# A change to a kernel

A Trainium2 kernel in raw Bass for eight cores. Each change is traced through the code before it is run; then its result is given, and at the end why.

## The inputs

From the reference program:

~~~python
kernel_name = 'mk_recurrent_d2_jaxref_r8_1193d6'
~~~

The reference program's inputs, by name, type and shape, before any split over the cores:

~~~text
L0_attn_x: float32 [2, 1024, 128]
L0_attn_wq: float32 [128, 128]
L0_attn_wk: float32 [128, 128]
L0_attn_wv: float32 [128, 128]
L0_attn_wo: float32 [128, 128]
L0_ffn_w_gate: float32 [352, 128]
L0_ffn_w_up: float32 [352, 128]
L0_ffn_w_down: float32 [128, 352]
L1_attn_w_qkvb: float32 [3088, 128]
L1_attn_w_o: float32 [128, 1024]
L1_attn_ln_g: float32 [128]
L1_attn_ln_b: float32 [128]
L1_ffn_Wr: float32 [128, 4]
L1_ffn_br: float32 [4]
L1_ffn_W1: float32 [4, 128, 512]
L1_ffn_b1: float32 [4, 512]
L1_ffn_W2: float32 [4, 512, 128]
L1_ffn_b2: float32 [4, 128]
~~~

## The kernel

This version passes the check below. Parts that the changes do not touch are left out, as marked.

~~~python
import concourse.bass as bass
from concourse import mybir
from contextlib import ExitStack
CORES = 8
P = 128
SEQS, SEQ, D = 2, 1024, 128
BLOCKS = SEQ // P
HALF = SEQ // 2
HB = BLOCKS // 2
CHUNKS = 4
CHUNK_TILES = [[(i, t) for i in (2 * n, 2 * n + 1) for t in range(SEQS)] for n in range(CHUNKS)]
DVE_TILES = (2, 1, 1, 0)
HEADS, DH = 16, 64
HD = HEADS * DH
FF0 = 352
BLK = 16
EXPERTS, FF1, TOPK = 4, 512, 2
FT = FF1 // P
NF = EXPERTS * FT
SMALL = HEADS + EXPERTS
NB = 3 * HD + SMALL
EPS = 1e-5
SCALE0 = float(D) ** -0.5
SCALE1 = float(DH) ** -0.5
def recurrent_d2_kernel(nc, x, w_attn0, w_gate_up, w_down, rope, w_qkvb, w_o, rows, w1, b1, w2, b2, out):
    fp32 = mybir.dt.float32
    i32 = mybir.dt.int32
    ALU = mybir.AluOpType
    ACT = mybir.ActivationFunctionType
    X_AX = mybir.AxisListType.X
    EXPONENT = 0x7F800000
    MAGIC = 1.5 * 2.0 ** 22
    ctx = ExitStack()
    with ctx:
        def sb(name, shape, dt=fp32):
            return ctx.enter_context(nc.sbuf_tensor(name, shape, dt))
        def pb(name, shape):
            return ctx.enter_context(nc.psum_tensor(name, shape, fp32))
        def sem(name):
            return ctx.enter_context(nc.semaphore(name))
        X = sb("X", [P, BLOCKS, SEQS, D])
        XN_ROPE = sb("XN_ROPE", [P, 4 * SEQ])
        XNT = sb("XNT", [P, SEQS, BLOCKS, P])
        KCS = sb("KCS", [P, 2, SEQS, SEQ])
        PRT = sb("PRT", [P, 2, SEQS, SEQ])
        XN = XN_ROPE[:, 0:2 * SEQ].rearrange("p (i t d) -> p i t d", i=BLOCKS, t=SEQS)
        ROPE = XN_ROPE[:, 2 * SEQ:4 * SEQ].rearrange("p (m s) -> p m s", m=2)
        KC, KS = KCS[:, 0, :, :], KCS[:, 1, :, :]
        PR, PT = PRT[:, 0, :, :], PRT[:, 1, :, :]
        WA = sb("WA", [P, 6, D])
        WVO = sb("WVO", [P, D])
        WGU_ALL = sb("WGU", [P, 2 * 3 * D])
        WGU = WGU_ALL[:, :].rearrange("p (n c k) -> p n c k", n=2, c=3)
        WD = sb("WD", [P, FF0])
        WGUT = sb("WGUT", [P, 2, FF0])
        WDT = sb("WDT", [P, 3, D])
        WB = sb("WB", [P, NB])
        W1 = sb("W1", [P, EXPERTS * FF1])
        WO = sb("WO", [P, HD // P, D])
        ROWS = sb("ROWS", [P, 2 * D + EXPERTS])
# ... lines 61 to 65 left out
        lower = sb("lower", [P, EXPERTS, EXPERTS])
        minus_half = sb("minus_half", [P, 4])
        table = sb("table", [P, 1])
# ... lines 69 to 73 left out
        QP = sb("QP", [P, 2, 2, SEQS, P])
        QR = sb("QR", [P, 2, SEQS, P])
        KRAW = sb("KRAW", [P, 2, SEQS, 2 * P])
        xq = sb("xq", [P, SEQS * D])
        xqT = sb("xqT", [P, SEQS, P])
        def quant_buffers(name, width):
            return [sb(f"{name}_{part}", [P, n]) for part, n in
                    (("amax", width // BLK), ("scale", width // BLK), ("twice", width // BLK), ("inv", width // BLK), ("exp", width))]
# ... lines 82 to 90 left out
        AT = sb("AT", [P, SEQS, P])
# ... lines 92 to 100 left out
        rstd1 = sb("rstd1", [P, SEQS])
        x1n = sb("x1n", [P, SEQS, D])
        x1T = sb("x1T", [P, SEQS, P])
        sm = sb("sm", [P, SEQS, SMALL])
        tb = sb("tb", [P, SEQS, HEADS])
        sig = sb("sig", [P, SEQS, HEADS])
        lg = sb("lg", [P, SEQS, EXPERTS])
        lmax = sb("lmax", [P, SEQS])
        ls = sb("ls", [P, SEQS, EXPERTS])
        lexp = sb("lexp", [P, SEQS, EXPERTS])
        gt = sb("gt", [P, SEQS, EXPERTS, EXPERTS])
        eq = sb("eq", [P, SEQS, EXPERTS, EXPERTS])
        rank = sb("rank", [P, SEQS, EXPERTS])
# ... lines 114 to 116 left out
        EX = XN_ROPE[:, :].rearrange("p (n c) -> p n c", n=4)
        F = KCS[:, :, :, :].rearrange("p m t s -> p (m t) s")
        PD = PRT[:, :, :, :].rearrange("p m t s -> p (m t) s")
        fs = sb("fs", [P, 4, HEADS])
        rs = sb("rs", [P, 4, HEADS])
        rr = sb("rr", [P, 4, HEADS])
        dots = sb("dots", [P, 4, HEADS])
        nd = sb("nd", [P, 4, HEADS])
        zz = sb("zz", [P, 3, HEADS])
        rz = sb("rz", [P, 3, HEADS])
        cc = sb("cc", [P, 10, HEADS])
        OX = sb("OX", [P, HD])
        OV = WB[:, 0:2 * HD].rearrange("p (t c) -> p t c", t=SEQS)
        OT = XNT
        hT = sb("hT", [P, 4, SEQS * P])
        HT_SLOTS = [hT[:, k, :] for k in range(4)] + [KRAW[:, k // 2, k % 2, :] for k in range(4)]
# ... lines 133 to 142 left out
        R0 = pb("R0", [P, 1024])
        R1 = pb("R1", [P, 1024])
        HH = pb("HH", [P, 1024])
        YY = pb("YY", [P, 1024])
        XT_SLOTS = (R0[:, 0:512], R0[:, 512:1024], R1[:, 0:512], R1[:, 512:1024])
        K_SLOTS = (HH[:, 512:1024], YY[:, 0:512], R0[:, 0:512], R0[:, 512:1024])
        S_SLOTS = (R1, HH)
        HQ_SLOTS = (YY[:, 512:1024], R0[:, 512:1024])
        GU_SLOTS = (YY, R0)
        QK_SLOTS = (R1, R0, HH, R1)
        V_SLOTS = (YY, R0)
        DOWN = (YY[:, 0:D], HH[:, 512:512 + D])
        X1T_SLOTS = (R0[:, 0:P], HH[:, 2 * P:3 * P])
        SM = R0[:, 768:768 + SEQS * SMALL]
        H = [HH[:, 0:256], HH[:, 512:768], R1[:, 0:256], R1[:, 512:768]] + [HH[:, f % 2 * 512:f % 2 * 512 + 256] for f in range(4, NF)]
        Y = [R1[:, k * 256:(k + 1) * 256] for k in range(EXPERTS)]
        OT_SLOTS = (HH, YY)
        WO_SLOTS = (R0[:, 0:D], R0[:, 512:512 + D])
# ... lines 161 to 164 left out
        wo_in, b2_in, rows_in = sem("wo_in"), sem("b2_in"), sem("rows_in")
        ident_zeroed, const_ready = sem("ident_zeroed"), sem("const_ready")
        dve_step = sem("dve_step")
# ... lines 168 to 183 left out
        hqT_done, hqT_copied, down_done, down_tanh = sem("hqT_done"), sem("hqT_copied"), sem("down_done"), sem("down_tanh")
        x1_ready, var1_ready, rstd1_ready, x1n_ready = sem("x1_ready"), sem("var1_ready"), sem("rstd1_ready"), sem("x1n_ready")
        x1T_done, x1T_ready = sem("x1T_done"), sem("x1T_ready")
        small_done, small_copied, beta_tanh = sem("small_done"), sem("small_copied"), sem("beta_tanh")
        logits_ready, lexp_ready, gates_ready = sem("logits_ready"), sem("lexp_ready"), sem("gates_ready")
        qk_done, qk_relu, qk_exp, feat_ready = sem("qk_done"), sem("qk_relu"), sem("qk_exp"), sem("feat_ready")
        prod_ready = sem("prod_ready")
        v_done = sem("v_done")
        o0_ready, v1_read, o1_ready = sem("o0_ready"), sem("v1_read"), sem("o1_ready")
# ... lines 193 to 199 left out
        def by_head(ap):
            return ap.rearrange("p (h d) -> p h d", d=DH)
        def by_seq(ap):
            return ap.rearrange("p (t k) -> p t k", t=SEQS)
        def flat(ap):
            return ap.rearrange("p t d -> p (t d)")
        @block.sync
        def _(sp):
# ... lines 208 to 211 left out
            sp.dma_start(WD[:, :], w_down).then_inc(wd_in, 16)
            sp.dma_start(WB[:, :], w_qkvb).then_inc(wb_in, 16)
            sp.dma_start(W1[:, :].rearrange("p (e f) -> p e f", e=EXPERTS), w1.rearrange("e d f -> d e f")).then_inc(w1_in, 16)
            sp.dma_start(ROWS[:, :], rows).then_inc(rows_in, 16)
            sp.dma_start(B1[:, :], b1).then_inc(b1_in, 16)
            sp.dma_start(B2[:, :], b2).then_inc(b2_in, 16)
# ... lines 218 to 224 left out
        def _(pool):
            gp = nc.gpsimd
            gp.memset(ident[:, :], 0.0).then_inc(ident_zeroed, 1)
            gp.memset(minus_half[:, :], -0.5).then_inc(const_ready, 1)
            gp.memset(lower[:, :, :], 0.0).then_inc(const_ready, 1)
            pool.wait_ge(ident_zeroed, 1)
            gp.affine_select(out=ident[:, :], in_=ident[:, :], compare_op=ALU.not_equal, fill=1.0, base=0,
                             pattern=[[-1, P]], channel_multiplier=1).then_inc(const_ready, 1)
            pool.wait_ge(const_ready, 3)
            for e in range(1, EXPERTS):
                gp.memset(lower[:, e, 0:e], 1.0).then_inc(const_ready, 1)
            def chunk_rstd(n):
                cols = slice(4 * n, 4 * n + 4)
                pool.wait_ge(var_ready, n + 1)
                gp.tensor_tensor(rstd[:, cols], ve[:, cols], minus_half[:, :], ALU.pow).then_inc(rstd_ready, 1)
            for n in range(CHUNKS):
                chunk_rstd(n)
            def fp4_scaled(w, q, b, inv_ready, mult):
                pool.wait_ge(inv_ready, 1)
                blocked = w.rearrange("p (n k) -> p n k", k=BLK)
                gp.tensor_tensor(blocked, blocked, q[3][:, b].unsqueeze(2).broadcast_to([P, b.stop - b.start, BLK]),
                                 ALU.mult).then_inc(mult, 1)
            def fp4_rounded(w, q, b, exp_ready, step, done):
                blocked = w.rearrange("p (n k) -> p n k", k=BLK)
                e = q[4][:, b.start * BLK:b.stop * BLK]
                pool.wait_ge(exp_ready, 1)
                gp.tensor_tensor(w, w, e, ALU.add).then_inc(step, 1)
                pool.wait_ge(step, 1)
                gp.tensor_tensor(w, w, e, ALU.subtract).then_inc(step, 1)
                pool.wait_ge(step, 2)
                gp.tensor_tensor(blocked, blocked, q[1][:, b].unsqueeze(2).broadcast_to([P, b.stop - b.start, BLK]),
                                 ALU.mult).then_inc(done, 1)
# ... lines 257 to 261 left out
            def sine(n):
                cols = slice(2 * n * P, 2 * n * P + 2 * P)
                pool.wait_ge(k_copied, n + 1)
                pool.wait_ge(rope_in[0], 16)
                gp.tensor_tensor(KS[:, :, cols], KRAW[:, n, :, :], ROPE[:, 1, cols].unsqueeze(1).broadcast_to([P, SEQS, 2 * P]),
                                 ALU.mult).then_inc(ks_ready, 1)
# ... lines 268 to 276 left out
            def product(n, f0, f1):
                pool.wait_ge(feat_ready, max(f0, f1) + 1)
                gp.tensor_tensor(PD[:, n, :], F[:, f0, :], F[:, f1, :], ALU.mult).then_inc(prod_ready, 1)
# ... lines 280 to 283 left out
            def rstd_out(t):
                pool.wait_ge(var2_ready, t + 1)
                gp.tensor_tensor(rstd2[:, t:t + 1], ve2[:, t:t + 1], minus_half[:, 0:1], ALU.pow).then_inc(rstd2_ready, 1)
# ... lines 287 to 289 left out
        def _(act):
# ... lines 291 to 297 left out
            def normalise(n):
                act.wait_ge(nmr_ready, n + 1)
                for i, t in CHUNK_TILES[n][DVE_TILES[n]:]:
                    col = 2 * i + t
                    sc.activation(XN[:, i, t, :], X[:, i, t, :], ACT.Identity, bias=nmr[:, col:col + 1],
                                  scale=rstd[:, col:col + 1]).then_inc(xn_act, 1)
            def copy_xnT(n):
                act.wait_ge(xnT_done, n + 1)
                sc.activation(XNT[:, :, 2 * n:2 * n + 2, :], XT_SLOTS[n].rearrange("p (t i k) -> p t i k", t=SEQS, i=2),
                              ACT.Copy).then_inc(xnT_ready, 1)
            def copy_keys(n):
                act.wait_ge(k_done, n + 1)
                sc.activation(KRAW[:, n, :, :], by_seq(K_SLOTS[n]), ACT.Copy).then_inc(k_copied, 1)
# ... lines 311 to 327 left out
            def gate(t):
                act.wait_ge(gu_done, t + 1)
                sc.activation(tg[:, t, :], GU_SLOTS[t][:, 0:FF0], ACT.Tanh, scale=0.5).then_inc(gate_tanh, 1)
            def exp_scores(t, h):
                act.wait_ge(nmax_ready, t + 1)
                sc.activation(PR[:, t, h * HALF:h * HALF + HALF], S_SLOTS[t][:, h * 512:h * 512 + 512], ACT.Exp,
                              bias=nmax[:, t:t + 1], scale=SCALE0, accum_out=rsum[:, t, h:h + 1]).then_inc(p_ready, 1)
            def copy_pT(t):
                act.wait_ge(pT_done, 2 * t + 1)
                sc.activation(PT[:, t, 0:HALF], S_SLOTS[t][:, 0:512], ACT.Copy).then_inc(pT_copied, 1)
            def copy_at(t):
                act.wait_ge(at_done, t + 1)
                sc.activation(AT[:, t, :], S_SLOTS[t][:, 0:P], ACT.Copy).then_inc(at_copied, 1)
            def copy_pT1(t):
                act.wait_ge(pT_done, 2 * t + 2)
                sc.activation(PT[:, t, HALF:SEQ], S_SLOTS[t][:, 512:1024], ACT.Copy).then_inc(pT_copied, 1)
            gate(0)
            gate(1)
            def copy_hidden(t):
                act.wait_ge(hqT_done, t + 1)
                sc.activation(hqT[:, 0:2, t, :], HQ_SLOTS[t][:, 0:2 * P].rearrange("p (c k) -> p c k", c=2), ACT.Copy).then_inc(hqT_copied, 1)
                sc.activation(hqT[0:96, 2, t, :], HQ_SLOTS[t][0:96, 2 * P:3 * P], ACT.Copy).then_inc(hqT_copied, 1)
            def tanh_down(t):
                act.wait_ge(down_done, t + 1)
                sc.activation(td[:, t, :], DOWN[t], ACT.Tanh, scale=0.5).then_inc(down_tanh, 1)
            def copy_x1T(t):
                act.wait_ge(x1T_done, t + 1)
                sc.activation(x1T[:, t, :], X1T_SLOTS[t], ACT.Copy).then_inc(x1T_ready, 1)
            exp_scores(0, 0)
            exp_scores(0, 1)
            copy_pT(0)
            copy_pT1(0)
            act.wait_ge(wdT_done, 1)
            sc.activation(WDT[:, 0:2, :].rearrange("p c d -> p (c d)"), YY[:, D:3 * D], ACT.Copy).then_inc(wdT_copied, 1)
            sc.activation(WDT[0:96, 2, :], YY[0:96, 3 * D:4 * D], ACT.Copy).then_inc(wdT_copied, 1)
            exp_scores(1, 0)
            exp_scores(1, 1)
# ... lines 365 to 373 left out
            def relu(n):
                act.wait_ge(qk_done, n + 1)
                sc.activation(EX[:, n, :], QK_SLOTS[n][:, :], ACT.Relu, scale=-1.0).then_inc(qk_relu, 1)
            def exp(n):
                act.wait_ge(qk_relu, n + 1)
                sc.activation(EX[:, n, :], EX[:, n, :], ACT.Exp, scale=-1.0).then_inc(qk_exp, 1)
            relu(0)
            exp(0)
# ... lines 382 to 384 left out
            relu(2)
            exp(2)
            act.wait_ge(small_done, 1)
            sc.activation(sm[:, :, :].rearrange("p t c -> p (t c)"), SM, ACT.Copy).then_inc(small_copied, 1)
            relu(3)
            act.wait_ge(small_copied, 1)
            sc.activation(tb[:, :, :], sm[:, :, 0:HEADS], ACT.Tanh, scale=0.5).then_inc(beta_tanh, 1)
            exp(3)
            act.wait_ge(logits_ready, 1)
            sc.activation(lexp[:, :, :], ls[:, :, :], ACT.Exp).then_inc(lexp_ready, 1)
            sc.activation(table[:, :], minus_half[:, 0:1], ACT.Gelu)
            act.wait_ge(b1_in, 16)
            def copy_oT(t, half):
                act.wait_ge(oT_done, 2 * t + half + 1)
                sc.activation(OT[:, t, 4 * half:4 * half + 4, :].rearrange("p c k -> p (c k)"),
                              OT_SLOTS[t][:, half * 512:half * 512 + 512], ACT.Copy).then_inc(oT_copied, 1)
            for f in range(NF):
                act.wait_ge(mlp1_done, f + 1)
                if f >= 8:
                    act.wait_ge(mlp2_done, f // FT - 1)
                sc.activation(HT_SLOTS[f % 8], H[f], ACT.Gelu, bias=B1[:, f:f + 1]).then_inc(hT_ready, 1)
            act.wait_ge(gwT_done, 1)
            sc.activation(gwT[:, :, :], by_seq(HH[0:EXPERTS, 0:256]), ACT.Copy).then_inc(gwT_copied, 1)
            act.wait_ge(bias_done, 1)
            sc.activation(mo[:, 1, :, :], by_seq(HH[:, 512:768]), ACT.Copy).then_inc(bias_copied, 1)
            for t in range(SEQS):
                for half in range(2):
                    copy_oT(t, half)
            act.wait_ge(moe_summed, 1)
            sc.activation(tm[:, :, :], mo[:, 1, :, :], ACT.Tanh).then_inc(moe_tanh, 1)
        @block.vector
        def _(dve):
            v = nc.vector
            steps = [0]
            def mark(ins):
                steps[0] += 1
                ins.then_inc(dve_step, 1)
                return steps[0]
            def need(step):
                dve.wait_ge(dve_step, step)
            def link(ins):
                need(mark(ins))
            def blocks(ap):
                return ap.rearrange("p (n k) -> p n k", k=BLK)
            def one_statistic(col):
                return v.bn_stats(st[:, col, :], X[:, col // 2, col % 2, :])
            def statistics(n):
                dve.wait_ge(x_in[n], 16)
                for col in range(4 * n, 4 * n + 4):
                    last = one_statistic(col)
                return mark(last)
            def moments(n, step):
                need(step)
                for col in range(4 * n, 4 * n + 4):
                    last = v.bn_aggr(mv[:, col, :], st[:, col, :])
                link(last)
                v.tensor_scalar(ve[:, 4 * n:4 * n + 4], mv[:, 4 * n:4 * n + 4, 1], EPS, None, ALU.add).then_inc(var_ready, 1)
            def normalise(n):
                dve.wait_ge(rstd_ready, n + 1)
                cols = slice(4 * n, 4 * n + 4)
                v.scalar_tensor_tensor(nmr[:, cols], mv[:, cols, 0], -1.0, rstd[:, cols], ALU.mult, ALU.mult).then_inc(nmr_ready, 1)
                for i, t in CHUNK_TILES[n][:DVE_TILES[n]]:
                    col = 2 * i + t
                    v.tensor_scalar(XN[:, i, t, :], X[:, i, t, :], mv[:, col, 0:1], rstd[:, col:col + 1],
                                    ALU.subtract, ALU.mult).then_inc(xn_dve, 1)
            def block_max(q, src, b):
                return v.tensor_reduce(q[0][:, b], blocks(src), axis=X_AX, op=ALU.max, apply_absolute_value=True)
            def block_scale(q, b):
                return v.tensor_scalar(q[1][:, b], q[0][:, b], 1.0 / 6.0, 1e-12, ALU.mult, ALU.max)
            def block_inverse(q, b):
                return v.reciprocal(q[3][:, b], q[1][:, b])
            def times(q, part, dst, src, b):
                n = b.stop - b.start
                return v.tensor_tensor(blocks(dst), blocks(src), q[part][:, b].unsqueeze(2).broadcast_to([P, n, BLK]), ALU.mult)
            def exponent(q, src, e):
                return v.tensor_scalar(q[4][:, e].bitcast(i32), src.bitcast(i32), EXPONENT, None, ALU.bitwise_and)
            def magic(q, e):
                return v.tensor_scalar(q[4][:, e], q[4][:, e], 1.0, MAGIC, ALU.max, ALU.mult)
            def round_up(q, a, e):
                return v.tensor_tensor(a, a, q[4][:, e], ALU.add)
            def round_off(q, a, e):
                return v.tensor_tensor(a, a, q[4][:, e], ALU.subtract)
# ... lines 467 to 503 left out
            Q = HH[:, 0:512].rearrange("p (m t k) -> p m t k", m=2, t=SEQS)
# ... lines 505 to 523 left out
            def chunk(n):
                return slice(2 * n * P, 2 * n * P + 2 * P)
            def of_chunk(n, source, table, dst):
                dve.wait_ge(k_copied if n < 2 else k_done, n + 1)
                dve.wait_ge(rope_in[n // 2], 16)
                v.tensor_tensor(dst[:, :, chunk(n)], source, ROPE[:, table, chunk(n)].unsqueeze(1).broadcast_to([P, SEQS, 2 * P]),
                                ALU.mult).then_inc(kc_ready, 1)
            def cosine(n):
                of_chunk(n, KRAW[:, n, :, :] if n < 2 else by_seq(K_SLOTS[n]), 0, KC)
            def sine(n):
                of_chunk(n, by_seq(K_SLOTS[n]), 1, KS)
# ... lines 535 to 565 left out
            def half_max(t, h):
                dve.wait_ge(scores_done, 2 * h + t + 1)
                return mark(v.tensor_reduce(smax[:, t, h:h + 1], S_SLOTS[t][:, h * 512:h * 512 + 512], axis=X_AX, op=ALU.max))
            def row_max(t, step):
                need(step)
                v.tensor_scalar(nmax[:, t:t + 1], smax[:, t, 0:1], smax[:, t, 1:2], -SCALE0, ALU.max, ALU.mult).then_inc(nmax_ready, 1)
# ... lines 572 to 577 left out
            def silu(t):
                dve.wait_ge(gate_tanh, t + 1)
                return mark(v.scalar_tensor_tensor(sg[:, t, :], tg[:, t, :], 1.0, GU_SLOTS[t][:, 0:FF0], ALU.add, ALU.mult))
            def times_up(t):
                v.tensor_tensor(sg[:, t, :], sg[:, t, :], GU_SLOTS[t][:, 512:512 + FF0], ALU.mult).then_inc(h_read, 1)
            nb = FF0 // BLK
            b, e = [slice(t * nb, t * nb + nb) for t in range(SEQS)], [slice(t * FF0, t * FF0 + FF0) for t in range(SEQS)]
            def half_scales(t):
                ins = v.tensor_scalar(q_h[2][:, b[t]], q_h[0][:, b[t]], 1.0 / 6.0, 2e-12, ALU.mult, ALU.max)
                step = mark(ins)
                v.tensor_scalar(q_h[1][:, b[t]], q_h[0][:, b[t]], 0.5 / 6.0, 1e-12, ALU.mult, ALU.max)
                return step
            def half_inverse(t):
                return v.reciprocal(q_h[3][:, b[t]], q_h[2][:, b[t]])
# ... lines 592 to 625 left out
            def ffn_gated(t):
                dve.wait_ge(down_tanh, t + 1)
                return mark(v.scalar_tensor_tensor(g0[:, t, :], td[:, t, :], 1.0, DOWN[t], ALU.add, ALU.mult))
            def attention_gated(t):
                dve.wait_ge(s_done, t + 1)
                return mark(v.scalar_tensor_tensor(g0[:, t, :], S_SLOTS[t][:, P:2 * P], rinv[:, t:t + 1], g0[:, t, :], ALU.mult, ALU.mult))
            def residual(t):
                v.scalar_tensor_tensor(x1[:, t, :], g0[:, t, :], 0.5, X[:, 0, t, :], ALU.mult, ALU.add).then_inc(x1_ready, 1)
            def variance(t):
                dve.wait_ge(x1_ready, t + 1)
                link(v.bn_stats(st1[:, t, :], x1[:, t, :]))
                link(v.bn_aggr(mv1[:, t, :], st1[:, t, :]))
                v.tensor_scalar(ve1[:, t:t + 1], mv1[:, t, 1:2], EPS, None, ALU.add).then_inc(var1_ready, 1)
            def normalise1(t):
                dve.wait_ge(rstd1_ready, t + 1)
                v.tensor_scalar(x1n[:, t, :], x1[:, t, :], mv1[:, t, 0:1], rstd1[:, t:t + 1], ALU.subtract,
                                ALU.mult).then_inc(x1n_ready, 1)
# ... lines 643 to 668 left out
            def features(n):
                dve.wait_ge(qk_exp, n + 1)
                v.scalar_tensor_tensor(F[:, n, :], QK_SLOTS[n][:, :], 0.0, EX[:, n, :], ALU.max, ALU.add).then_inc(feat_ready, 1)
            def sum_features(n):
                dve.wait_ge(feat_ready, n + 1)
                return mark(v.tensor_reduce(fs[:, n, :], by_head(F[:, n, :]), axis=X_AX, op=ALU.add))
            def dot(n, k):
                dve.wait_ge(prod_ready, k)
                return mark(v.tensor_reduce(dots[:, n, :], by_head(PD[:, n, :]), axis=X_AX, op=ALU.add))
            def weigh(dst, values, coef):
                return v.tensor_tensor(by_head(dst), by_head(values),
                                       cc[:, coef, :].unsqueeze(2).broadcast_to([P, HEADS, DH]), ALU.mult)
            features(0)
            s0 = sum_features(0)
            features(1)
            s1 = sum_features(1)
            features(2)
            dve.wait_ge(small_copied, 1)
            dve.wait_ge(rows_in, 16)
            link(v.tensor_tensor(lg[:, :, :], sm[:, :, HEADS:SMALL],
                                 ROWS[:, 2 * D:].unsqueeze(1).broadcast_to([P, SEQS, EXPERTS]), ALU.add))
            link(v.tensor_reduce(lmax[:, :], lg[:, :, :], axis=X_AX, op=ALU.max))
            v.tensor_tensor(ls[:, :, :], lg[:, :, :], lmax[:, :].unsqueeze(2).broadcast_to([P, SEQS, EXPERTS]),
                            ALU.subtract).then_inc(logits_ready, 1)
            full = [P, SEQS, EXPERTS, EXPERTS]
            other = lg[:, :, :].unsqueeze(2).broadcast_to(full)
            theirs = lg[:, :, :].unsqueeze(3).broadcast_to(full)
            dve.wait_ge(const_ready, 6)
            v.tensor_tensor(gt[:, :, :, :], other, theirs, ALU.is_gt)
            link(v.tensor_tensor(eq[:, :, :, :], other, theirs, ALU.is_equal))
            link(v.tensor_tensor(eq[:, :, :, :], eq[:, :, :, :], lower[:, :, :].unsqueeze(1).broadcast_to(full), ALU.mult))
            k = mark(v.tensor_tensor(gt[:, :, :, :], gt[:, :, :, :], eq[:, :, :, :], ALU.add))
            features(3)
            need(k)
            k = mark(v.tensor_reduce(rank[:, :, :], gt[:, :, :, :], axis=X_AX, op=ALU.add))
            s2 = sum_features(2)
            s3 = sum_features(3)
            need(s3)
            ks = mark(v.reciprocal(rs[:, :, :], fs[:, :, :]))
            d0 = dot(0, 1)
            d1 = dot(1, 2)
            d3 = dot(3, 3)
            dve.wait_ge(beta_tanh, 1)
            kb = mark(v.tensor_scalar(sig[:, :, :], tb[:, :, :], 0.5, 0.5, ALU.mult, ALU.add))
            need(ks)
            v.tensor_tensor(rr[:, 1:3, :], rs[:, 1:3, :], rs[:, 2:4, :], ALU.mult)
            v.tensor_tensor(rr[:, 0, :], rs[:, 0, :], rs[:, 1, :], ALU.mult)
            ks = mark(v.tensor_tensor(rr[:, 3, :], rs[:, 1, :], rs[:, 3, :], ALU.mult))
            dve.wait_ge(lexp_ready, 1)
            need(k)
            k = mark(v.scalar_tensor_tensor(wsel[:, :, :], rank[:, :, :], float(TOPK), lexp[:, :, :], ALU.is_lt, ALU.mult))
            need(ks)
            ks = mark(v.tensor_tensor(nd[:, 0:2, :], dots[:, 0:2, :], rr[:, 0:2, :], ALU.mult))
            need(k)
            k = mark(v.tensor_reduce(wsum[:, :], wsel[:, :, :], axis=X_AX, op=ALU.add))
            need(ks)
            ks = mark(v.tensor_scalar(zz[:, 0, :], nd[:, 0, :], EPS, None, ALU.add))
            need(k)
            k = mark(v.reciprocal(wsum[:, :], wsum[:, :]))
            need(ks)
            ks = mark(v.reciprocal(rz[:, 0, :], zz[:, 0, :]))
            need(k)
            v.scalar_tensor_tensor(gw[:, :, :], wsel[:, :, :], 0.5, wsum[:, :].unsqueeze(2).broadcast_to([P, SEQS, EXPERTS]),
                                   ALU.mult, ALU.mult).then_inc(gates_ready, 1)
            need(ks)
            link(v.scalar_tensor_tensor(cc[:, 9, :], sig[:, 0, :], SCALE1 / (1 + EPS), rz[:, 0, :], ALU.mult, ALU.mult))
            d2 = dot(2, 4)
            ks = mark(v.tensor_tensor(cc[:, 0, :], cc[:, 9, :], nd[:, 0, :], ALU.mult))
            need(d2)
            k = mark(v.tensor_tensor(nd[:, 2:4, :], dots[:, 2:4, :], rr[:, 2:4, :], ALU.mult))
            need(ks)
            dve.wait_ge(v_done, 1)
            weigh(OV[:, 0, :], V_SLOTS[0][:, :], 0).then_inc(o0_ready, 1)
            need(k)
            k = mark(v.tensor_scalar(zz[:, 1, :], nd[:, 3, :], EPS, None, ALU.add))
            d1 = mark(v.scalar_tensor_tensor(zz[:, 2, :], nd[:, 1, :], EPS, nd[:, 2, :], ALU.add, ALU.add))
            v.tensor_tensor(cc[:, 4, :], sig[:, 1, :], nd[:, 2, :], ALU.mult)
            need(d1)
            k = mark(v.reciprocal(rz[:, 1:3, :], zz[:, 1:3, :]))
            need(k)
            k = mark(v.tensor_tensor(cc[:, 3, :], nd[:, 3, :], rz[:, 1, :], ALU.mult))
            v.scalar_tensor_tensor(cc[:, 8, :], sig[:, 0, :], SCALE1 / (1 + EPS), rz[:, 2, :], ALU.mult, ALU.mult)
            need(k)
            k = mark(v.tensor_tensor(cc[:, 5, :], cc[:, 4, :], cc[:, 3, :], ALU.mult))
            need(k)
            d1 = mark(v.scalar_tensor_tensor(cc[:, 1, :], cc[:, 5, :], SCALE1, rz[:, 2, :], ALU.mult, ALU.mult))
            k = mark(v.tensor_tensor(cc[:, 6, :], cc[:, 5, :], cc[:, 3, :], ALU.mult))
            need(d1)
            dve.wait_ge(v_done, 2)
            weigh(OV[:, 1, :], V_SLOTS[1][:, :], 1).then_inc(v1_read, 1)
            need(k)
            link(v.tensor_tensor(cc[:, 7, :], nd[:, 1, :], cc[:, 6, :], ALU.subtract))
            link(v.tensor_tensor(cc[:, 2, :], cc[:, 7, :], cc[:, 8, :], ALU.mult))
            k = mark(weigh(OX[:, :], V_SLOTS[0][:, :], 2))
            need(k)
            dve.wait_ge(v1_read, 1)
            for half in range(2):
                cols = slice(half * 512, half * 512 + 512)
                v.tensor_tensor(OV[:, 1, cols], OV[:, 1, cols], OX[:, cols], ALU.add).then_inc(o1_ready, 1)
            def weigh_expert(ex):
                for t in range(SEQS):
                    y = Y[ex][:, t * D:(t + 1) * D]
                    ins = v.scalar_tensor_tensor(mo[:, ex % 2, t, :], y, gw[:, t, ex:ex + 1], mo[:, (ex + 1) % 2, t, :],
                                                 ALU.mult, ALU.add)
                return ins
            dve.wait_ge(gates_ready, 1)
            dve.wait_ge(bias_copied, 1)
            for ex in range(EXPERTS):
# ... lines 777 to 779 left out
                else:
                    weigh_expert(ex).then_inc(moe_summed, 1)
            def attended(t):
                dve.wait_ge(wo_done, t + 1)
                return mark(v.tensor_tensor(y1[:, t, :], WO_SLOTS[t], x1n[:, t, :], ALU.add))
            def statistic2(t):
                return mark(v.bn_stats(st2[:, t, :], y1[:, t, :]))
            def moments2(t):
                return mark(v.bn_aggr(mv2[:, t, :], st2[:, t, :]))
            def variance2(t):
                v.tensor_scalar(ve2[:, t:t + 1], mv2[:, t, 1:2], EPS, None, ALU.add).then_inc(var2_ready, 1)
            def centred(t):
                return mark(v.scalar_tensor_tensor(yn[:, t, :], y1[:, t, :], mv2[:, t, 0:1], gscale[:, t, :], ALU.subtract, ALU.mult))
            def result(t):
                dve.wait_ge(rstd2_ready, t + 1)
                v.scalar_tensor_tensor(OUT[:, t, :], yn[:, t, :], rstd2[:, t:t + 1], gbias[:, t, :], ALU.mult, ALU.add).then_inc(out_ready, 1)
            need(attended(0))
            need(statistic2(0))
            need(moments2(0))
            variance2(0)
            dve.wait_ge(moe_tanh, 1)
            link(v.scalar_tensor_tensor(gm[:, :, :], tm[:, :, :], 1.0, mo[:, 1, :, :], ALU.add, ALU.mult))
            kg = mark(v.tensor_tensor(gscale[:, :, :], gm[:, :, :], ROWS[:, 0:D].unsqueeze(1).broadcast_to([P, SEQS, D]), ALU.mult))
            kb = mark(v.tensor_tensor(gbias[:, :, :], gm[:, :, :], ROWS[:, D:2 * D].unsqueeze(1).broadcast_to([P, SEQS, D]), ALU.mult))
            ky = attended(1)
            need(kg)
            kc = centred(0)
            need(ky)
            ky = statistic2(1)
            need(kb)
            kb = mark(v.tensor_tensor(gbias[:, :, :], gbias[:, :, :], x1[:, :, :], ALU.add))
            need(ky)
            need(moments2(1))
            variance2(1)
            need(kc)
            need(kb)
            result(0)
            need(centred(1))
            result(1)
        @block.tensor
        def _(pe):
            mm = nc.tensor.matmul
            tr = nc.tensor.transpose
            pe.wait_ge(const_ready, 3)
            for _ in range(22):
                tr(YY[:, 512:512 + P], ident[:, :], ident[:, :])
            def transpose_xn(n):
                for tile in range(4):
                    i, t = tile // 2, tile % 2
                    before = sum(DVE_TILES[:n])
                    if tile < DVE_TILES[n]:
                        pe.wait_ge(xn_dve, before + tile + 1)
                    else:
                        pe.wait_ge(xn_act, 4 * n - before + tile - DVE_TILES[n] + 1)
                    last = tr(XT_SLOTS[n][:, (2 * t + i) * P:(2 * t + i + 1) * P], XN[:, 2 * n + i, t, :], ident[:, :])
                last.then_inc(xnT_done, 1)
            def keys(n):
                pe.wait_ge(xnT_ready, n + 1)
                mm(K_SLOTS[n], WA[:, 2, :], XNT[:, :, 2 * n:2 * n + 2, :], start=True, stop=True).then_inc(k_done, 1)
            transpose_xn(0)
            pe.wait_ge(wa_in, 16)
# ... lines 841 to 845 left out
            transpose_xn(1)
            mm(YY[:, 896:1024], WA[:, 4, :], WA[:, 5, :], start=True, stop=True).then_inc(wvo_done, 1)
            keys(1)
            transpose_xn(2)
# ... lines 850 to 857 left out
            def scores(h, t):
                pe.wait_ge(qr_ready, 2)
                pe.wait_ge(kc_ready, (2, 6)[h])
                if h == 0:
                    pe.wait_ge(ks_ready, 2)
                cols = slice(h * HALF, h * HALF + HALF)
                mm(S_SLOTS[t][:, h * 512:h * 512 + 512], QR[:, 0, t, :], KC[:, t, cols], start=True, stop=False)
                mm(S_SLOTS[t][:, h * 512:h * 512 + 512], QR[:, 1, t, :], KS[:, t, cols], start=False, stop=True).then_inc(scores_done, 1)
            def transpose_gate_up(n):
                pe.wait_ge((wgate_quant, wup_quant)[n], 1)
                for c in range(3):
                    w = min(P, FF0 - c * P)
                    last = tr(YY[:, n * 512 + c * P:n * 512 + c * P + w], WGU[0:w, n, c, :], ident[0:w, 0:w])
                last.then_inc(wguT_done, 1)
            def gate_up(t):
                for n in range(2):
                    last = mm(GU_SLOTS[t][:, n * 512:n * 512 + FF0], xqT[:, t, :], WGUT[:, n, :], start=True, stop=True)
                last.then_inc(gu_done, 1)
# ... lines 876 to 885 left out
            def transpose_p(t, h):
                pe.wait_ge(p_ready, 2 * t + h + 1)
                for i in range(HB):
                    last = tr(S_SLOTS[t][:, h * 512 + i * P:h * 512 + (i + 1) * P],
                              PR[:, t, h * HALF + i * P:h * HALF + (i + 1) * P], ident[:, :])
                last.then_inc(pT_done, 1)
            def attend(t):
                for i in range(BLOCKS):
                    if i % HB == 0:
                        pe.wait_ge(pT_copied, 2 * t + i // HB + 1)
                    last = mm(S_SLOTS[t][:, 0:P], XN[:, i, t, :], PT[:, t, i * P:(i + 1) * P], start=i == 0, stop=i == BLOCKS - 1)
                last.then_inc(at_done, 1)
            def attention_out(t):
                pe.wait_ge(at_copied, t + 1)
                mm(S_SLOTS[t][:, P:2 * P], AT[:, t, :], WVO[:, :], start=True, stop=True).then_inc(s_done, 1)
            def transpose_hidden(t):
                pe.wait_ge(hq_ready, t + 1)
                for n in range(3):
                    w = min(P, FF0 - n * P)
                    last = tr(HQ_SLOTS[t][0:w, n * P:(n + 1) * P], sg[:, t, n * P:n * P + w], ident[:, :])
                last.then_inc(hqT_done, 1)
            def down(t):
                pe.wait_ge(hqT_copied, 2 * t + 2)
                for n in range(3):
                    w = min(P, FF0 - n * P)
                    last = mm(DOWN[t], hqT[0:w, n, t, :], WDT[0:w, n, :], start=n == 0, stop=n == 2)
                last.then_inc(down_done, 1)
            def transpose_x1n(t):
                pe.wait_ge(x1n_ready, t + 1)
                tr(X1T_SLOTS[t], x1n[:, t, :], ident[:, :]).then_inc(x1T_done, 1)
            def transpose_w_down():
                pe.wait_ge(wd_quant, 1)
                pe.wait_ge(h_read, 1)
                for c in range(3):
                    w = min(P, FF0 - c * P)
                    last = tr(YY[0:w, (c + 1) * D:(c + 2) * D], WD[:, c * P:c * P + w], ident[:, :])
                last.then_inc(wdT_done, 1)
            def project(t, col, R, m):
                return mm(R[:, m * 512:m * 512 + 512], x1T[:, t, :], WB[:, col + m * 512:col + m * 512 + 512], start=True, stop=True)
# ... lines 925 to 943 left out
            project(0, HD, QK_SLOTS[1], 0)
            project(0, HD, QK_SLOTS[1], 1).then_inc(qk_done, 1)
            def values(t, half):
                return project(t, 2 * HD, V_SLOTS[t], half)
            values(0, 0)
            transpose_x1n(1)
            values(0, 1).then_inc(v_done, 1)
            pe.wait_ge(x1T_ready, 2)
            project(1, 0, QK_SLOTS[2], 0)
            project(1, 0, QK_SLOTS[2], 1).then_inc(qk_done, 1)
            pe.wait_ge(feat_ready, 1)
            project(1, HD, QK_SLOTS[3], 0)
            project(1, HD, QK_SLOTS[3], 1).then_inc(qk_done, 1)
            pe.wait_ge(feat_ready, 2)
            for t in range(SEQS):
                last = mm(SM[:, t * SMALL:(t + 1) * SMALL], x1T[:, t, :], WB[:, 3 * HD:], start=True, stop=True)
            last.then_inc(small_done, 1)
            values(1, 0)
            pe.wait_ge(small_copied, 1)
            values(1, 1).then_inc(v_done, 1)
            def mlp1(f):
                if f < 4:
                    pe.wait_ge(feat_ready, (3, 3, 4, 4)[f])
                else:
                    pe.wait_ge(hT_ready, f - 3 if f < 6 else f - 1)
                mm(H[f], W1[:, f * P:(f + 1) * P], x1T[:, :, :].rearrange("p t k -> p (t k)"),
                   start=True, stop=True).then_inc(mlp1_done, 1)
            def mlp2(ex, quarter):
                t, half = quarter // 2, quarter % 2
                y = Y[ex][:, t * D:(t + 1) * D]
                first = ex * FT + half * FT // 2
                for f in range(first, first + FT // 2):
                    pe.wait_ge(hT_ready, max(f + 1, 4))
                    last = mm(y, HT_SLOTS[f % 8][:, t * P:(t + 1) * P], W2[:, f, :], start=f == ex * FT, stop=f == (ex + 1) * FT - 1)
                if quarter == 3:
                    last.then_inc(mlp2_done, 1)
            def moe(f0, f1):
                for f in range(f0, f1):
                    if f < NF:
                        mlp1(f)
                    if f > FT:
                        mlp2((f - FT - 1) // FT, (f - FT - 1) % FT)
            def transpose_heads(t):
                for n in range(HD // P):
                    if t == 0:
                        pe.wait_ge(o0_ready, 1)
                    else:
                        pe.wait_ge(o1_ready, n // 4 + 1)
                    last = tr(OT_SLOTS[t][:, n * P:(n + 1) * P], OV[:, t, n * P:(n + 1) * P], ident[:, :])
                    if n % 4 == 3:
                        last.then_inc(oT_done, 1)
            def heads_out(t):
                pe.wait_ge(oT_copied, 2 * t + 2)
                for n in range(HD // P):
                    last = mm(WO_SLOTS[t], OT[:, t, n, :], WO[:, n, :], start=n == 0, stop=n == HD // P - 1)
                last.then_inc(wo_done, 1)
# ... lines 1000 to 1022 left out
def kernel(**inputs):
# ... lines 1024 to 1048 left out
    for core in range(CORES):
# ... lines 1050 to 1053 left out
    args = [nc.dram_tensor(f"in_{name}", maps[0][f"in_{name}"].shape, mybir.dt.from_np(maps[0][f"in_{name}"].dtype),
                           kind="ExternalInput").ap() for name in order]
    args.append(nc.dram_tensor("out_dram", (P, SEQS, D), mybir.dt.float32, kind="ExternalOutput").ap())
# ... lines 1057 to 1061 left out
~~~

## The check

Each version is built for the chip and then run in the instruction-level simulator with its race detector on. The run must end, and the outputs must be finite and agree with the reference within bounds. A version can fail by a data race, a semaphore race, a deadlock, NaN or inf, wrong values, a read of memory that it has not written, or a refusal by the build. The simulator fills memory that was never written with NaN and refuses most reads of bytes that still belong to an earlier tile. The race detector takes semaphore waits and drains, with what follows from them, as order. Queue order serves between TensorE's matmuls and transposes, except in the row-tile case below; on another engine it does not order a compute instruction's write after an earlier compute instruction's read, whatever the distance. It also counts as data races, when nothing orders them, two engines on one PSUM bank and 32-partition quadrant, reads included; two matmuls from different row tiles of one tiling mode into one bank and quadrant; and two Pool instructions in which different Q7 cores both read or both write the same 16 partitions, the cores being counted from each operand's start partition. A wait on an engine's compute instruction covers its earlier compute instructions. Most reads of SBUF or PSUM bytes last written under another tensor's name are refused, padding included.

## Change 1, to the kernel above

~~~diff
--- before.py
+++ after.py
@@ -101,12 +101,10 @@
         rstd1 = sb("rstd1", [P, SEQS])
         x1n = sb("x1n", [P, SEQS, D])
         x1T = sb("x1T", [P, SEQS, P])
-        sm = sb("sm", [P, SEQS, SMALL])
         tb = sb("tb", [P, SEQS, HEADS])
         sig = sb("sig", [P, SEQS, HEADS])
-        lg = sb("lg", [P, SEQS, EXPERTS])
-        lmax = sb("lmax", [P, SEQS])
-        ls = sb("ls", [P, SEQS, EXPERTS])
+        nlg = sb("nlg", [P, SEQS, EXPERTS])
+        nlmax = sb("nlmax", [P, SEQS])
         lexp = sb("lexp", [P, SEQS, EXPERTS])
         gt = sb("gt", [P, SEQS, EXPERTS, EXPERTS])
         eq = sb("eq", [P, SEQS, EXPERTS, EXPERTS])
@@ -153,7 +151,7 @@
         V_SLOTS = (YY, R0)
         DOWN = (YY[:, 0:D], HH[:, 512:512 + D])
         X1T_SLOTS = (R0[:, 0:P], HH[:, 2 * P:3 * P])
-        SM = R0[:, 768:768 + SEQS * SMALL]
+        SM = R0[:, 768:768 + SEQS * SMALL].rearrange("p (t c) -> p t c", t=SEQS)
         H = [HH[:, 0:256], HH[:, 512:768], R1[:, 0:256], R1[:, 512:768]] + [HH[:, f % 2 * 512:f % 2 * 512 + 256] for f in range(4, NF)]
         Y = [R1[:, k * 256:(k + 1) * 256] for k in range(EXPERTS)]
         OT_SLOTS = (HH, YY)
@@ -184,7 +182,7 @@
         hqT_done, hqT_copied, down_done, down_tanh = sem("hqT_done"), sem("hqT_copied"), sem("down_done"), sem("down_tanh")
         x1_ready, var1_ready, rstd1_ready, x1n_ready = sem("x1_ready"), sem("var1_ready"), sem("rstd1_ready"), sem("x1n_ready")
         x1T_done, x1T_ready = sem("x1T_done"), sem("x1T_ready")
-        small_done, small_copied, beta_tanh = sem("small_done"), sem("small_copied"), sem("beta_tanh")
+        small_done, beta_tanh, logits_read = sem("small_done"), sem("beta_tanh"), sem("logits_read")
         logits_ready, lexp_ready, gates_ready = sem("logits_ready"), sem("lexp_ready"), sem("gates_ready")
         qk_done, qk_relu, qk_exp, feat_ready = sem("qk_done"), sem("qk_relu"), sem("qk_exp"), sem("feat_ready")
         prod_ready = sem("prod_ready")
@@ -385,14 +383,12 @@
             relu(2)
             exp(2)
             act.wait_ge(small_done, 1)
-            sc.activation(sm[:, :, :].rearrange("p t c -> p (t c)"), SM, ACT.Copy).then_inc(small_copied, 1)
+            sc.activation(tb[:, :, :], SM[:, :, 0:HEADS], ACT.Tanh, scale=0.5).then_inc(beta_tanh, 1)
             relu(3)
-            act.wait_ge(small_copied, 1)
-            sc.activation(tb[:, :, :], sm[:, :, 0:HEADS], ACT.Tanh, scale=0.5).then_inc(beta_tanh, 1)
             exp(3)
             act.wait_ge(logits_ready, 1)
-            sc.activation(lexp[:, :, :], ls[:, :, :], ACT.Exp).then_inc(lexp_ready, 1)
-            sc.activation(table[:, :], minus_half[:, 0:1], ACT.Gelu)
+            for t in range(SEQS):
+                sc.activation(lexp[:, t, :], nlg[:, t, :], ACT.Exp, bias=nlmax[:, t:t + 1], scale=-1.0).then_inc(lexp_ready, 1)
             act.wait_ge(b1_in, 16)
             def copy_oT(t, half):
                 act.wait_ge(oT_done, 2 * t + half + 1)
@@ -682,25 +678,18 @@
             s0 = sum_features(0)
             features(1)
             s1 = sum_features(1)
+            dve.wait_ge(small_done, 1)
+            dve.wait_ge(beta_tanh, 1)
+            dve.wait_ge(rows_in, 16)
+            v.scalar_tensor_tensor(nlg[:, :, :], SM[:, :, HEADS:SMALL], -1.0, ROWS[:, 2 * D:].unsqueeze(1).broadcast_to([P, SEQS, EXPERTS]),
+                                   ALU.mult, ALU.subtract).then_inc(logits_read, 1)
+            dve.wait_ge(logits_read, 1)
+            v.tensor_reduce(nlmax[:, :], nlg[:, :, :], axis=X_AX, op=ALU.min).then_inc(logits_ready, 1)
             features(2)
-            dve.wait_ge(small_copied, 1)
-            dve.wait_ge(rows_in, 16)
-            link(v.tensor_tensor(lg[:, :, :], sm[:, :, HEADS:SMALL],
-                                 ROWS[:, 2 * D:].unsqueeze(1).broadcast_to([P, SEQS, EXPERTS]), ALU.add))
-            link(v.tensor_reduce(lmax[:, :], lg[:, :, :], axis=X_AX, op=ALU.max))
-            v.tensor_tensor(ls[:, :, :], lg[:, :, :], lmax[:, :].unsqueeze(2).broadcast_to([P, SEQS, EXPERTS]),
-                            ALU.subtract).then_inc(logits_ready, 1)
             full = [P, SEQS, EXPERTS, EXPERTS]
-            other = lg[:, :, :].unsqueeze(2).broadcast_to(full)
-            theirs = lg[:, :, :].unsqueeze(3).broadcast_to(full)
-            dve.wait_ge(const_ready, 6)
-            v.tensor_tensor(gt[:, :, :, :], other, theirs, ALU.is_gt)
-            link(v.tensor_tensor(eq[:, :, :, :], other, theirs, ALU.is_equal))
-            link(v.tensor_tensor(eq[:, :, :, :], eq[:, :, :, :], lower[:, :, :].unsqueeze(1).broadcast_to(full), ALU.mult))
-            k = mark(v.tensor_tensor(gt[:, :, :, :], gt[:, :, :, :], eq[:, :, :, :], ALU.add))
+            other = nlg[:, :, :].unsqueeze(2).broadcast_to(full)
+            theirs = nlg[:, :, :].unsqueeze(3).broadcast_to(full)
             features(3)
-            need(k)
-            k = mark(v.tensor_reduce(rank[:, :, :], gt[:, :, :, :], axis=X_AX, op=ALU.add))
             s2 = sum_features(2)
             s3 = sum_features(3)
             need(s3)
@@ -708,58 +697,61 @@
             d0 = dot(0, 1)
             d1 = dot(1, 2)
             d3 = dot(3, 3)
-            dve.wait_ge(beta_tanh, 1)
-            kb = mark(v.tensor_scalar(sig[:, :, :], tb[:, :, :], 0.5, 0.5, ALU.mult, ALU.add))
             need(ks)
             v.tensor_tensor(rr[:, 1:3, :], rs[:, 1:3, :], rs[:, 2:4, :], ALU.mult)
             v.tensor_tensor(rr[:, 0, :], rs[:, 0, :], rs[:, 1, :], ALU.mult)
             ks = mark(v.tensor_tensor(rr[:, 3, :], rs[:, 1, :], rs[:, 3, :], ALU.mult))
-            dve.wait_ge(lexp_ready, 1)
-            need(k)
+            dve.wait_ge(beta_tanh, 1)
+            kb = mark(v.tensor_scalar(sig[:, :, :], tb[:, :, :], 0.5, 0.5, ALU.mult, ALU.add))
+            d2 = dot(2, 4)
+            dve.wait_ge(const_ready, 6)
+            v.tensor_tensor(gt[:, :, :, :], other, theirs, ALU.is_lt)
+            k = mark(v.tensor_tensor(eq[:, :, :, :], other, theirs, ALU.is_equal))
+            need(d2)
+            kn = mark(v.tensor_tensor(nd[:, :, :], dots[:, :, :], rr[:, :, :], ALU.mult))
+            need(k)
+            k = mark(v.tensor_tensor(eq[:, :, :, :], eq[:, :, :, :], lower[:, :, :].unsqueeze(1).broadcast_to(full), ALU.mult))
+            need(kn)
+            v.tensor_scalar(zz[:, 0, :], nd[:, 0, :], EPS, None, ALU.add)
+            v.tensor_scalar(zz[:, 1, :], nd[:, 3, :], EPS, None, ALU.add)
+            kz = mark(v.scalar_tensor_tensor(zz[:, 2, :], nd[:, 1, :], EPS, nd[:, 2, :], ALU.add, ALU.add))
+            need(k)
+            k = mark(v.tensor_tensor(gt[:, :, :, :], gt[:, :, :, :], eq[:, :, :, :], ALU.add))
+            need(kz)
+            kz = mark(v.reciprocal(rz[:, :, :], zz[:, :, :]))
+            need(k)
+            k = mark(v.tensor_reduce(rank[:, :, :], gt[:, :, :, :], axis=X_AX, op=ALU.add))
+            k4 = mark(v.tensor_tensor(cc[:, 4, :], sig[:, 1, :], nd[:, 2, :], ALU.mult))
+            need(kz)
+            k9 = mark(v.scalar_tensor_tensor(cc[:, 9, :], sig[:, 0, :], SCALE1 / (1 + EPS), rz[:, 0, :], ALU.mult, ALU.mult))
+            k3 = mark(v.tensor_tensor(cc[:, 3, :], nd[:, 3, :], rz[:, 1, :], ALU.mult))
+            k8 = mark(v.scalar_tensor_tensor(cc[:, 8, :], sig[:, 0, :], SCALE1 / (1 + EPS), rz[:, 2, :], ALU.mult, ALU.mult))
+            need(k9)
+            k0 = mark(v.tensor_tensor(cc[:, 0, :], cc[:, 9, :], nd[:, 0, :], ALU.mult))
+            need(k3)
+            k5 = mark(v.tensor_tensor(cc[:, 5, :], cc[:, 4, :], cc[:, 3, :], ALU.mult))
+            need(k0)
+            dve.wait_ge(v_done, 1)
+            weigh(OV[:, 0, :], V_SLOTS[0][:, :], 0).then_inc(o0_ready, 1)
+            dve.wait_ge(lexp_ready, 2)
             k = mark(v.scalar_tensor_tensor(wsel[:, :, :], rank[:, :, :], float(TOPK), lexp[:, :, :], ALU.is_lt, ALU.mult))
-            need(ks)
-            ks = mark(v.tensor_tensor(nd[:, 0:2, :], dots[:, 0:2, :], rr[:, 0:2, :], ALU.mult))
+            k1 = mark(v.scalar_tensor_tensor(cc[:, 1, :], cc[:, 5, :], SCALE1, rz[:, 2, :], ALU.mult, ALU.mult))
+            k6 = mark(v.tensor_tensor(cc[:, 6, :], cc[:, 5, :], cc[:, 3, :], ALU.mult))
             need(k)
             k = mark(v.tensor_reduce(wsum[:, :], wsel[:, :, :], axis=X_AX, op=ALU.add))
-            need(ks)
-            ks = mark(v.tensor_scalar(zz[:, 0, :], nd[:, 0, :], EPS, None, ALU.add))
+            need(k6)
+            k7 = mark(v.tensor_tensor(cc[:, 7, :], nd[:, 1, :], cc[:, 6, :], ALU.subtract))
             need(k)
             k = mark(v.reciprocal(wsum[:, :], wsum[:, :]))
-            need(ks)
-            ks = mark(v.reciprocal(rz[:, 0, :], zz[:, 0, :]))
+            need(k7)
+            k2 = mark(v.tensor_tensor(cc[:, 2, :], cc[:, 7, :], cc[:, 8, :], ALU.mult))
             need(k)
             v.scalar_tensor_tensor(gw[:, :, :], wsel[:, :, :], 0.5, wsum[:, :].unsqueeze(2).broadcast_to([P, SEQS, EXPERTS]),
                                    ALU.mult, ALU.mult).then_inc(gates_ready, 1)
-            need(ks)
-            link(v.scalar_tensor_tensor(cc[:, 9, :], sig[:, 0, :], SCALE1 / (1 + EPS), rz[:, 0, :], ALU.mult, ALU.mult))
-            d2 = dot(2, 4)
-            ks = mark(v.tensor_tensor(cc[:, 0, :], cc[:, 9, :], nd[:, 0, :], ALU.mult))
-            need(d2)
-            k = mark(v.tensor_tensor(nd[:, 2:4, :], dots[:, 2:4, :], rr[:, 2:4, :], ALU.mult))
-            need(ks)
-            dve.wait_ge(v_done, 1)
-            weigh(OV[:, 0, :], V_SLOTS[0][:, :], 0).then_inc(o0_ready, 1)
-            need(k)
-            k = mark(v.tensor_scalar(zz[:, 1, :], nd[:, 3, :], EPS, None, ALU.add))
-            d1 = mark(v.scalar_tensor_tensor(zz[:, 2, :], nd[:, 1, :], EPS, nd[:, 2, :], ALU.add, ALU.add))
-            v.tensor_tensor(cc[:, 4, :], sig[:, 1, :], nd[:, 2, :], ALU.mult)
-            need(d1)
-            k = mark(v.reciprocal(rz[:, 1:3, :], zz[:, 1:3, :]))
-            need(k)
-            k = mark(v.tensor_tensor(cc[:, 3, :], nd[:, 3, :], rz[:, 1, :], ALU.mult))
-            v.scalar_tensor_tensor(cc[:, 8, :], sig[:, 0, :], SCALE1 / (1 + EPS), rz[:, 2, :], ALU.mult, ALU.mult)
-            need(k)
-            k = mark(v.tensor_tensor(cc[:, 5, :], cc[:, 4, :], cc[:, 3, :], ALU.mult))
-            need(k)
-            d1 = mark(v.scalar_tensor_tensor(cc[:, 1, :], cc[:, 5, :], SCALE1, rz[:, 2, :], ALU.mult, ALU.mult))
-            k = mark(v.tensor_tensor(cc[:, 6, :], cc[:, 5, :], cc[:, 3, :], ALU.mult))
-            need(d1)
+            need(k2)
+            k = mark(weigh(OX[:, :], V_SLOTS[0][:, :], 2))
             dve.wait_ge(v_done, 2)
             weigh(OV[:, 1, :], V_SLOTS[1][:, :], 1).then_inc(v1_read, 1)
-            need(k)
-            link(v.tensor_tensor(cc[:, 7, :], nd[:, 1, :], cc[:, 6, :], ALU.subtract))
-            link(v.tensor_tensor(cc[:, 2, :], cc[:, 7, :], cc[:, 8, :], ALU.mult))
-            k = mark(weigh(OX[:, :], V_SLOTS[0][:, :], 2))
             need(k)
             dve.wait_ge(v1_read, 1)
             for half in range(2):
@@ -793,27 +785,28 @@
             def result(t):
                 dve.wait_ge(rstd2_ready, t + 1)
                 v.scalar_tensor_tensor(OUT[:, t, :], yn[:, t, :], rstd2[:, t:t + 1], gbias[:, t, :], ALU.mult, ALU.add).then_inc(out_ready, 1)
-            need(attended(0))
-            need(statistic2(0))
-            need(moments2(0))
-            variance2(0)
             dve.wait_ge(moe_tanh, 1)
             link(v.scalar_tensor_tensor(gm[:, :, :], tm[:, :, :], 1.0, mo[:, 1, :, :], ALU.add, ALU.mult))
             kg = mark(v.tensor_tensor(gscale[:, :, :], gm[:, :, :], ROWS[:, 0:D].unsqueeze(1).broadcast_to([P, SEQS, D]), ALU.mult))
             kb = mark(v.tensor_tensor(gbias[:, :, :], gm[:, :, :], ROWS[:, D:2 * D].unsqueeze(1).broadcast_to([P, SEQS, D]), ALU.mult))
-            ky = attended(1)
-            need(kg)
-            kc = centred(0)
-            need(ky)
-            ky = statistic2(1)
+            ky = attended(0)
             need(kb)
             kb = mark(v.tensor_tensor(gbias[:, :, :], gbias[:, :, :], x1[:, :, :], ALU.add))
             need(ky)
-            need(moments2(1))
-            variance2(1)
+            need(statistic2(0))
+            need(moments2(0))
+            variance2(0)
+            need(kg)
+            kc = centred(0)
+            ky = attended(1)
+            need(ky)
+            ky = statistic2(1)
             need(kc)
             need(kb)
             result(0)
+            need(ky)
+            need(moments2(1))
+            variance2(1)
             need(centred(1))
             result(1)
         @block.tensor
@@ -956,10 +949,10 @@
             project(1, HD, QK_SLOTS[3], 1).then_inc(qk_done, 1)
             pe.wait_ge(feat_ready, 2)
             for t in range(SEQS):
-                last = mm(SM[:, t * SMALL:(t + 1) * SMALL], x1T[:, t, :], WB[:, 3 * HD:], start=True, stop=True)
+                last = mm(SM[:, t, :], x1T[:, t, :], WB[:, 3 * HD:], start=True, stop=True)
             last.then_inc(small_done, 1)
             values(1, 0)
-            pe.wait_ge(small_copied, 1)
+            pe.wait_ge(logits_read, 1)
             values(1, 1).then_inc(v_done, 1)
             def mlp1(f):
                 if f < 4:
~~~

### Trace

1. The diff, hunk by hunk.
 - Buffers: `sm`, `lg`, `lmax`, `ls` go; `nlg` [P,2,4] and `nlmax` [P,2] come.
 - `SM` becomes a 3-D view of R0 columns 768 to 807, in R0's second bank.
 - Semaphores: `small_copied` goes, `logits_read` comes.
 - ACT: the copy of SM goes; tanh reads SM directly; the exp of logits becomes two activations with `bias=nlmax`, `scale=-1.0`; the Gelu table warm-up goes.
 - DVE: logits are computed before `features(2)`, negated; rank work moves later; the `nd`, `zz`, `rz`, `cc` chain is reordered and interleaved with the gates.
 - DVE tail: attended, statistics and gate work are reordered.
 - PE: the small matmul writes `SM[:, t, :]`; `values(1, 1)` waits for `logits_read`.

2. Can PE, ACT and DVE meet in R0's second bank? PE writes SM after `feat_ready` 2, so `features(1)` has read R0. ACT's tanh waits `small_done` 1. DVE waits `small_done` 1 and then `beta_tanh` 1, so it starts after ACT's read. PE then does `values(1, 0)` in R0's first bank, and `pe.wait_ge(logits_read, 1)` stands before `values(1, 1)` writes columns 512 to 1023. The increment sits on the SM-reading instruction itself, and that instruction follows ACT's read through `beta_tanh`. Closed.

3. Does the earlier DVE wait make a cycle? `beta_tanh` needs `small_done`, which needs PE past `feat_ready` 2; features 0 and 1 precede the new wait. ACT must pass `relu(2)` and `exp(2)` first, which need `qk_done` 3 and not `features(2)`. After tanh, `relu(3)` needs `qk_done` 4, issued by PE before the small matmul. No printed cycle. ACT's `logits_ready` comes from DVE before `features(2)`, so that wait is met too.

4. Are the negated logits the same function? `nlg` = SM·(-1) - bias = -l. `nlmax` = min(-l) = -lmax. The activation gives exp(-nlg + nlmax) = exp(l - lmax). `is_lt` on the negated values equals `is_gt` on the originals; equality is unchanged. `nlg` is [P,2,4] with one PSUM input and one SBUF input, `ROWS`, so the one-PSUM-input limit holds; the bias is a [P,1] operand. The reduce waits `logits_read` 1, so `nlg` has landed. `logits_ready` rides on the reduce and covers both. `lexp_ready` gets 2 increments from ACT, and DVE waits for 2. Closed.

5. DVE chain up to `rz`. `d2` is marked after all of `rr`, `sig` and the other dots, so `need(d2)` covers every input of the four-row `nd`. The `k` mark on `is_equal` also covers the `is_lt` before it. `need(kn)` precedes the three `zz` writes; `kz` marks the last, so `need(kz)` covers all three for `reciprocal(rz)`. `eq` is multiplied after its mark, and `gt` added after the product's mark. The rank reduce follows `need(k)`. Each read here has a wait behind its writer.

6. Number the next marks from the rank reduce as r: `k4` is r+1, `k9` r+2, `k3` r+3, `k8` r+4, `k0` r+5, `k5` r+6. Waits: `need(kz)` is below r and covers `rz` for `k9`, `k3`, `k8`. `need(k9)` is r+2, which covers `cc[:, 9]` for `k0` and also rank. `need(k3)` is r+3, which covers `cc[:, 3]` and `cc[:, 4]` for `k5`. `need(k0)` is r+5, which covers `cc[:, 0]` for `weigh(OV[:, 0, :], ...)`. Next is wsel, r+7; its rank input was covered at r+2.

7. Who waits for r+6? `k5 = mark(v.tensor_tensor(cc[:, 5, :], ...))` writes `cc[:, 5]`. `k1 = mark(v.scalar_tensor_tensor(cc[:, 1, :], cc[:, 5, :], ...))` and `k6`, `cc[:, 6]` from `cc[:, 5]`, read it. Between stand `need(k0)` (r+5, one short), `dve.wait_ge(v_done, 1)`, the weigh, `dve.wait_ge(lexp_ready, 2)` and wsel. `v_done` 1 comes from PE's `values(0, 1)`, behind nothing that follows `k5`. `lexp_ready` 2 comes from ACT behind `logits_ready`, which DVE raised long before. The weigh raises `o0_ready`, on which DVE does not wait here. The name `k5` is never passed to `need`. The first wait at or above r+6 is `need(k)` for wsel, r+7, and it comes after both reads.

8. Could queue distance stand in? Weigh and wsel lie between. The Trainium skill (VectorE page) says the DRAIN is no data-visibility fence: a same-engine read after write can be stale, though it measured that one intervening op removed the staleness. The check's order, however, comes from semaphore waits and drains, and a pipeline DRAIN in a profile is not an explicit drain instruction. So values would likely be right on timing, but the write of `cc[:, 5]` and its two reads have no accepted order. This is followed to a failure: a data race on SBUF within DVE.

9. Remaining part of that block. `need(k)` at wsel then covers `k5`, but too late. `need(k6)` covers `cc[:, 6]` and `cc[:, 1]`; `need(k7)` covers `cc[:, 7]`, with `k8` long done; `need(k2)` covers `cc[:, 2]` for OX. The OV0 weigh overwrites WB columns 0 to 1023, last read by `project(1, 0)`; `features(3)` earlier waited `qk_exp` 4, hence `qk_done` 4. OV1 overwrites the key columns, covered by the same wait. OX reads YY after `v_done` 1. The final adds wait OX's mark and `v1_read`.

10. Tail. `gm` is linked before its two uses. `need(kb)` precedes the in-place `gbias` add; `need(ky)` precedes `statistic2(0)`; `need(kg)` precedes `centred(0)`. `result(0)` has `need(kc)`, `need(kb)` and `rstd2_ready` 1. `moments2(1)` follows `need(ky)`; `centred(1)` follows `need(moments2(1))`. `moe_tanh` does not depend on `attended`. No fault here.

11. Weighing. PSUM handover, counts and algebra close. The one fault is the missing wait on r+6 before `k1` and `k6`; no schedule of the printed lines gives that order, so the detector should report a data race. The remaining doubt is whether it credits two intervening instructions for a read after a write.

Verdict before the run: it fails with a data race (chance of passing: 10 in 100).

### Result

The version failed with a data race.

~~~text
RaceCondition: Single-core race (core 0)
READ(cc) without proper synchronization with prior op WRITE(cc) which is DVE instruction #164, but this READ is only synchronized with DVE instructions through #163.
Prior Instruction I-594 : DVE TensorTensor wait:S[dve_step]>=85 out=[dt.float32@cc_set+80:[[160, 128], [1, 16]]] in=[dt.float32@cc_set+64:[[160, 128], [1, 16]], dt.float32@cc_set+48:[[160, 128], [1, 16]]] op=AluOpType.mult  update:S[dve_step]++1
Current Instruction I-600 : DVE TensorScalarPtr out=[dt.float32@cc_set+16:[[160, 128], [1, 16]]] in=[dt.float32@cc_set+80:[[160, 128], [1, 16]], 0.125, dt.float32@rz_set+32:[[48, 128], [1, 16]]] op0=AluOpType.mult reverse0=False op1=AluOpType.mult reverse1=False apply_transpose=False is_tensor_scalar_addr=False is_scalar_tensor_tensor=True is_tensor_tensor_scan=False negate_second_output=False  update:S[dve_step]++1
~~~

## Trying a fix

Step 7 found this. I-594 is `k5`, its `dve_step>=85` is `need(k3)`, and I-600 is `k1`, reading `cc[:, 5, :]`. With r+3 at 85, `need(k0)` stops at 87, while DVE #164 raises 88. Waiting on `k5` before `k1` also orders `k6`.

~~~diff
--- before.py
+++ after.py
@@ -736,4 +736,5 @@
             dve.wait_ge(lexp_ready, 2)
             k = mark(v.scalar_tensor_tensor(wsel[:, :, :], rank[:, :, :], float(TOPK), lexp[:, :, :], ALU.is_lt, ALU.mult))
+            need(k5)
             k1 = mark(v.scalar_tensor_tensor(cc[:, 1, :], cc[:, 5, :], SCALE1, rz[:, 2, :], ALU.mult, ALU.mult))
             k6 = mark(v.tensor_tensor(cc[:, 6, :], cc[:, 5, :], cc[:, 3, :], ALU.mult))
~~~

`need(k5)` adds no increment, and its count is raised by an earlier DVE instruction, so no later number shifts and no cycle arises. Both readers of `cc[:, 5, :]` follow it. The other unnamed marks, `k4`, `k8` and `k1`, are covered by `need(k3)`, `need(k0)` and `need(k6)`. The risk left is a second fault that the stop at I-600 hid, in the reordered tail or against left-out PE lines. Chance of passing: 88 in 100.

The patched version passed the check.

The run confirms that the one added wait closes the only fault reported; the patched version was not run on a chip. It cures the fault and gives up only the freedom of `k1` and `k6` to start before `k5` completes. `need(k5)` in place of `need(k0)` would also serve, holding the first weigh too. "The other unnamed marks" leaves out some: `kb` of `sig` is passed to no `need` either, and `need(d2)` covers it.

## Why change 1 failed

The rule comes from the check: semaphore waits and drains make order, queue position on DVE does not serve for a read after a write. Before the change, a `need(k)` stood directly between the write of `cc[:, 5, :]` and its readers.

On the chip: the Trainium skill's VectorE page measured that one intervening DVE op removes such staleness, and the first weigh and `wsel` intervene, so stale values are unlikely, though not guaranteed absent; not run.

The trace in hindsight. The trace's forecast was right, for the right cause. Steps 6 and 7 decided it, by numbering the marks and finding the wait one short. The doubt left in step 11, whether two intervening DVE instructions would be credited, is settled: the detector does not credit them. The patched version adds only `need(k5)` and passes, so the closures of the PSUM handover, the negated logits and the tail met no objection in that run. Step 8's remark on likely values was not tested.

To carry over. When a DVE chain is reordered and its marks are interleaved, match every reader with a wait or drain, standing between it and its writer, that covers the writer, such as a `need` at or above the writer's mark; a mark name never passed to `need` should be traced to a later covering wait before the first read.
